# A change to a kernel

A Trainium2 kernel in Tile. Each change is traced through the code before it is run; then its result is given, and at the end why.

## The inputs

From the reference program:

~~~python
kernel_name = 'mk_cond_resid_d2_seqx_r2_c85c95'
~~~

The reference program's inputs, by name, type and shape:

~~~text
x: float32 [8, 512, 512]
cond_1024: float32 [8, 512]
L0_cond_base_layer: float32 [512, 512]
L0_cond_w1: float32 [512, 512]
L0_cond_b1: float32 [512]
L0_cond_w2: float32 [512, 8192]
L0_cond_b2: float32 [8192]
L0_cond_ln_g: float32 [512]
L0_cond_ln_b: float32 [512]
L1_cond_router_W: float32 [1024, 8]
L1_cond_router_bias: float32 [8]
L1_cond_w1: float32 [512, 1024]
L1_cond_w3: float32 [512, 1024]
L1_cond_w2: float32 [1024, 512]
L1_cond_W1e: float32 [8, 512, 512]
L1_cond_W2e: float32 [8, 512, 512]
~~~

## The kernel

This version passes the check below.

~~~python
from contextlib import ExitStack
import concourse.bass as bass
import concourse.tile as tile
from concourse import mybir
from concourse.masks import make_identity
from concourse._compat import with_exitstack
F32 = mybir.dt.float32
F16 = mybir.dt.float16
I32 = mybir.dt.int32
U32 = mybir.dt.uint32
AF = mybir.ActivationFunctionType
ALU = mybir.AluOpType
AX = mybir.AxisListType
P = 128
D = 512
NB = 8
NT = 32
NE = 8
HS = 1024
RANK = 8
NSLOT = 71
NST = 5
PRE = (0, 5, 3, 4, 1)
POST = (2, 6, 7)
LN_EPS = 1e-5
SX = 16.0
SBASE = 16.0
SXA = 64.0
SH = 64.0
SW = 1024.0
SZ = 4.0
SG = 0.25
PASSES = ((0, 0), (0, 1), (1, 0))
@with_exitstack
def cond_resid_kernel(
    ctx: ExitStack,
    tc: tile.TileContext,
    x: bass.AP,
    cond: bass.AP,
    base_layer: bass.AP,
    c_w1: bass.AP,
    c_b1: bass.AP,
    c_w2: bass.AP,
    c_b2: bass.AP,
    ln_g: bass.AP,
    ln_b: bass.AP,
    router_W: bass.AP,
    router_bias: bass.AP,
    s_w1: bass.AP,
    s_w3: bass.AP,
    s_w2: bass.AP,
    W1e: bass.AP,
    W2e: bass.AP,
    out: bass.AP,
):
    nc = tc.nc
    PSUM = bass.MemoryType.PSUM
    xf = x.flatten_outer_dims()
    cst = ctx.enter_context(tc.tile_pool(name="cst", bufs=1, side="left"))
    big = ctx.enter_context(tc.tile_pool(name="big", bufs=1, side="left"))
    dram = ctx.enter_context(tc.tile_pool(name="dram", bufs=1, space=bass.MemoryType.DRAM))
    ps = ctx.enter_context(tc.tile_pool(name="ps", bufs=1, space=PSUM))
    x2d = dram.tile([NT * P, 2 * D], F16, name="x2d")
    bd = dram.tile([NB * 4 * P, D], F32, name="bd")
    yd = dram.tile([NSLOT * P, D], F32, name="yd")
    def bank(tag, bufs, name, shape=(P, 512), dtype=F32):
        return ps.tile(list(shape), dtype, tag=tag, bufs=bufs, name=name)
    def split(hi, lo, src, scale, lo_engine=None):
        nc.scalar.activation(hi, src, AF.Copy, scale=scale)
        (lo_engine or nc.vector).scalar_tensor_tensor(lo, src, scale, hi, op0=ALU.mult, op1=ALU.subtract)
    identF = cst.tile([P, P], F32, name="identF")
    make_identity(nc, identF)
    bias8 = cst.tile([P, NE], F32, name="bias8")
    s_all = cst.tile([P, NT, NE], F32, name="s_all")
    r16 = cst.tile([P, 4, 16], F16, name="r16")
    tb = cst.tile([P, NB, NE], F32, name="tb")
    sl = cst.tile([P, 2, NT], U32, name="sl")
    gate = cst.tile([P, 2, NT], F32, name="gate")
    ids = cst.tile([P, NSLOT], U32, name="ids")
    eidx = cst.tile([1, NSLOT], I32, name="eidx")
    xt = big.tile([P, NB, 4, 2, 4, P], F16, name="xt")
    ws1 = big.tile([P, 2, 4, HS], F16, name="ws1")
    ws3 = big.tile([P, 2, 4, HS], F16, name="ws3")
    ws2 = big.tile([P, 2, 8, D], F16, name="ws2")
    wk = ctx.enter_context(tc.tile_pool(name="wk", bufs=1, side="left", reuse_waits="tile"))
    w2e = xt.rearrange("p e t h c m -> p e (t h c m)").rearrange("p e (h c o) -> p e h c o", h=2, c=4)
    room = [w[:, h].rearrange("p c n -> p (c n)")[:, k * 2048 : (k + 1) * 2048] for w in (ws1, ws3) for h in range(2) for k in range(2)]
    w2st, w2hl = room[:NST], [v.rearrange("p (h w) -> p h w", h=2) for v in room[NST:]]
    w2st = [v.bitcast(F32) for v in w2st]
    ws2v = ws2.rearrange("p a f o -> p (a f o)")
    xbp = ws2v[:, 0 : NB * 4 * 96].rearrange("p (b c m) -> p b c m", b=NB, c=4)
    y0a = ws2v[:, 4096:8192].bitcast(F32).rearrange("p (t o) -> p t o", t=4)
    def transposed(dst, src):
        nc.sync.dma_start_transpose(dst, src)
    def stile(tag, bufs, name, shape=(P, D), dtype=F32):
        return wk.tile(list(shape), dtype, tag=tag, bufs=bufs, name=name)
    def shared_blocks(blocks):
        prev = None
        def second(lo, hi):
            b, f, a, py, _ = prev
            for t in range(lo, hi):
                for i, (ha, hw) in enumerate(PASSES):
                    nc.tensor.matmul(
                        py[t],
                        a[:, ha, t * P : (t + 1) * P],
                        ws2[:, hw, f, :],
                        start=(f == 0 and i == 0),
                        stop=(f == 7 and i == 2),
                    )
        def finished():
            b, f, _, py, finish = prev
            if f == 7:
                for t in range(4):
                    finish(b, t, py[t])
        py = None
        for b, xsrc, finish in blocks:
            for f in range(8):
                pp = []
                for i, w in enumerate((ws1, ws3)):
                    pp.append(bank(("p1", "p3")[i], 1, f"pp{b}_{f}_{i}"))
                    n = 0
                    for c in range(4):
                        for hw, hx in PASSES:
                            nc.tensor.matmul(
                                pp[i],
                                w[:, hw, c, f * P : (f + 1) * P],
                                xsrc[:, :, hx, c, :],
                                start=(n == 0),
                                stop=(n == 11),
                            )
                            n += 1
                    yield b, f, i
                s = stile("s", 2, f"s{b}_{f}")
                nc.scalar.activation(s, pp[0], AF.Silu, scale=1.0 / SW)
                mark["dve"] = nc.vector.tensor_tensor(s, pp[1], s, op=ALU.mult)
                a = stile("aT", 2, f"a{b}_{f}", (P, 2, D), F16)
                split(a[:, 0, :], a[:, 1, :], s, SG / SW)
                if prev is not None:
                    second(0, 2)
                    yield b, f, 2
                    second(2, 4)
                    finished()
                    yield b, f, 3
                if f == 0:
                    py = [bank("py", 4, f"py{b}_{t}") for t in range(4)]
                prev = (b, f, a, py, finish)
        yield None
        second(0, 4)
        finished()
    mark = {}
    KS = 1.0 / (SG * SW * 3.0)
    spot = cst.tile([P, 1], F32, name="spot")
    def warm_table(func):
        nc.scalar.activation(spot, identF[:, 0:1], func)
    rest = {}
    def preload(b, t):
        if t < 4 and b != PRE[-1]:
            rest[b, t] = wtile("xg", 3, f"rest{b}_{t}", (P, 2 * D), F16)
            r0 = b * 512 + t * P
            nc.sync.dma_start(rest[b, t], x2d[r0 : r0 + P, :])
    def finish_pre(b, t, py):
        r0 = b * 512 + t * P
        acc = stile("fx", 3, f"facc{b}_{t}")
        if b == PRE[-1]:
            if t % 2:
                nc.scalar.activation(acc, py, AF.Copy, scale=KS)
            else:
                nc.vector.tensor_scalar_mul(acc, py, KS)
        else:
            xh = rest.pop((b, t))
            nc.vector.scalar_tensor_tensor(acc, py, KS, xh[:, 0:D], op0=ALU.mult, op1=ALU.add)
            nc.vector.tensor_tensor(acc, acc, xh[:, D : 2 * D], op=ALU.add)
            preload(b, t + 2)
        nc.sync.dma_start(bd[r0 : r0 + P, :], acc)
    with ExitStack() as c12:
        p12 = c12.enter_context(tc.tile_pool(name="p12", bufs=1, side="right", reuse_waits="tile"))
        identH = p12.tile([P, P], F16, name="identH")
        nc.vector.tensor_copy(identH, identF)
        y0r = p12.tile([P, 2, 4, D], F32, name="y0r")
        def y0_of(b, t):
            if b == 0:
                return y0a[:, t, :]
            if b < 3:
                return y0r[:, b - 1, t, :]
            return early(b + 3)[:, t, :]
        b1sb = p12.tile([P, 4], F32, name="b1sb")
        rwsb = p12.tile([P, 8, NE], F32, name="rwsb")
        b2sb = p12.tile([P, 2, 4, RANK], F32, name="b2sb")
        bw = p12.tile([P, 2, 4, D], F16, name="bw")
        def early(b):
            v = xt[:, b].rearrange("p t h c m -> p (t h c m)").bitcast(F32)
            return v.rearrange("p (c o) -> p c o", c=4)
        def base_weights(c):
            st = early(5)[:, c, :]
            nc.sync.dma_start(st, base_layer[c * P : (c + 1) * P, :])
            d = st[:, c * P : (c + 1) * P]
            nc.vector.scalar_tensor_tensor(d, identF, 2.0, d, op0=ALU.mult, op1=ALU.add)
            split(bw[:, 0, c, :], bw[:, 1, c, :], st, SBASE)
        def x_load(b, h):
            xs = p12.tile([P, 2, D], F32, tag="stg", bufs=4, name=f"xs{b}_{h}")
            r0 = b * 512 + h * 256
            nc.sync.dma_start(xs, xf[r0 : r0 + 256, :].rearrange("(t p) c -> p t c", p=P))
            return xs
        def x_turn(b, t, xs):
            pt = bank(("tr", "rs")[t % 2], 1, f"xp{b}_{t}", (P, 4, P))
            for c in range(4):
                nc.tensor.transpose(pt[:, c, :], xs[:, c * P : (c + 1) * P], identF)
            split(xt[:, b, t, 0], xt[:, b, t, 1], pt, SX)
        def x_block(b):
            for h in range(2):
                xs = x_load(b, h)
                for i in range(2):
                    x_turn(b, 2 * h + i, xs[:, i, :])
        def base_mm(po, b, t, stop):
            n = 0
            for c in range(4):
                for hx, hb in PASSES:
                    nc.tensor.matmul(
                        po,
                        xt[:, b, t, hx, c, :],
                        bw[:, hb, c, :],
                        start=(n == 0),
                        stop=(stop and n == 11),
                    )
                    n += 1
        def base_block(b):
            for t in range(4):
                po = bank(("p1", "p3")[t % 2], 1, f"pb{b}_{t}")
                base_mm(po, b, t, True)
                nc.scalar.activation(y0_of(b, t), po, AF.Copy, scale=1.0 / (SX * SBASE))
        ones8 = p12.tile([NB, P], F32, name="ones8")
        nc.vector.memset(ones8, 1.0)
        opening = c12.enter_context(ExitStack())
        opening.enter_context(
            tc.manual_schedule(engines={mybir.EngineType.DVE, mybir.EngineType.Activation})
        )
        cond_sb = p12.tile([NB, D], F32, tag="x2", bufs=2, name="cond_sb")
        gb = w2hl[-1][:NB].rearrange("p h w -> p (h w)").bitcast(F32).rearrange("p (a d) -> p a d", a=2)
        warm_table(AF.Sqrt)
        for t in range(4):
            xs = p12.tile([P, D], F32, tag="stg", bufs=4, name=f"xs0_{t}")
            nc.sync.dma_start(xs, xf[t * P : (t + 1) * P, :])
            base_weights(t)
            if t == 0:
                nc.sync.dma_start(cond_sb, cond)
                nc.sync.dma_start(gb[:, 0, :], ln_g[None, :].to_broadcast([NB, D]))
                nc.sync.dma_start(gb[:, 1, :], ln_b[None, :].to_broadcast([NB, D]))
            x_turn(0, t, xs)
            if t == 2:
                cT = p12.tile([P, 2, 4, NB], F32, name="cT")
                pct = bank("py", 4, "pct", (P, 2, 4, NB))
                for i, src in enumerate((ae, cond_sb)):
                    for c in range(4):
                        nc.tensor.transpose(pct[:, i, c, :], src[:, c * P : (c + 1) * P], identF[:NB, :NB])
                nc.vector.tensor_copy(cT, pct)
            if t == 1:
                stats = p12.tile([NB, 6], F32, name="stats")
                nc.vector.bn_stats(stats, cond_sb)
                mv = p12.tile([NB, 2], F32, name="mv")
                nc.vector.bn_aggr(mv, stats)
                ve = p12.tile([NB, 1], F32, name="ve")
                nc.vector.tensor_scalar_add(ve, mv[:, 1:2], LN_EPS)
                rec = p12.tile([NB, 1], F32, name="rec")
                nc.vector.reciprocal(rec, ve)
                rs0 = p12.tile([NB, 1], F32, name="rs0")
                nc.scalar.activation(rs0, rec, AF.Sqrt)
                warm_table(AF.Gelu)
                tn = p12.tile([NB, 1], F32, name="tn")
                nc.vector.tensor_mul(tn, rs0, rs0)
                nc.vector.tensor_mul(tn, tn, ve)
                nc.vector.tensor_scalar(tn, tn, -0.5, 1.5, op0=ALU.mult, op1=ALU.add)
                rs = p12.tile([NB, 1], F32, name="rs")
                nc.vector.tensor_mul(rs, rs0, tn)
                ae = p12.tile([NB, D], F32, tag="x2", bufs=2, name="ae")
                nc.vector.tensor_scalar(ae, cond_sb, mv[:, 0:1], rs, op0=ALU.subtract, op1=ALU.mult)
                nc.vector.tensor_mul(ae, ae, gb[:, 0, :])
                nc.vector.tensor_add(ae, ae, gb[:, 1, :])
        w1st = early(7)
        for h in range(2):
            nc.sync.dma_start(
                w1st[:, 2 * h : 2 * h + 2, :],
                c_w1[h * 256 : (h + 1) * 256, :].rearrange("(c p) j -> p c j", p=P),
            )
        with nc.allow_non_contiguous_dma(reason="small vectors"):
            nc.sync.dma_start(b1sb, c_b1.rearrange("(c p) -> p c", p=P))
        pht = bank("py", 4, "pht", (P, 4, NB))
        for j in range(4):
            for c in range(4):
                nc.tensor.matmul(
                    pht[:, j, :],
                    w1st[:, c, j * P : (j + 1) * P],
                    cT[:, 0, c, :],
                    start=(c == 0),
                    stop=(c == 3),
                )
        hF = p12.tile([P, 4, NB], F32, name="hF")
        opening.close()
        for j in range(4):
            nc.scalar.activation(hF[:, j, :], pht[:, j, :], AF.Gelu, bias=b1sb[:, j : j + 1])
        h16 = p12.tile([P, 4, 16], F16, name="h16")
        split(h16[:, :, 0:8], h16[:, :, 8:16], hF, SH)
        x_block(1)
        with nc.allow_non_contiguous_dma(reason="small vectors"):
            nc.sync.dma_start(rwsb, router_W.rearrange("(c p) e -> p c e", p=P))
            nc.sync.dma_start(b2sb, c_b2.rearrange("(a c p r) -> p a c r", a=2, p=P, r=RANK))
        nc.sync.dma_start(bias8, router_bias[None, :].to_broadcast([P, NE]))
        split(r16[:, :, 0:8], r16[:, :, 8:16], rwsb[:, 0:4, :], SW)
        ptl = bank("py", 4, "ptl", (NB, NE))
        for c in range(4):
            nc.tensor.matmul(
                ptl, cT[:, 1, c, :], rwsb[:, 4 + c, :], start=(c == 0), stop=(c == 3)
            )
        tl = p12.tile([NB, NE], F32, name="tl")
        nc.vector.tensor_copy(tl, ptl)
        tld = p12.tile([NB, NB, NE], F32, name="tld")
        nc.vector.tensor_tensor(
            tld,
            tl[:, None, :].to_broadcast([NB, NB, NE]),
            identF[:NB, :NB, None].to_broadcast([NB, NB, NE]),
            op=ALU.mult,
        )
        ptb = bank("py", 4, "ptb", (P, NB, NE))
        nc.tensor.matmul(ptb, ones8, tld, start=True, stop=True)
        nc.vector.tensor_copy(tb, ptb)
        pxw = [bank("py", 4, f"pxw{a}", (P, 4, RANK, 16)) for a in range(2)]
        xab = [p12.tile([P, 4 * RANK, NB], F32, tag="sz", bufs=6, name=f"xab{a}") for a in range(2)]
        xap = p12.tile([P, NB, 4, 96], F16, name="xap")
        nc.gpsimd.memset(xap.rearrange("p b c m -> p (b c m)").bitcast(F32), 0.0)
        nc.gpsimd.memset(xbp.rearrange("p b c m -> p (b c m)").bitcast(F32), 0.0)
        xbt = p12.tile([96, NB, D], F16, name="xbt")
        def w2_piece(n):
            a, ch, kc = n // 16, (n // 4) % 4, n % 4
            st, wh = w2st[n % NST], w2hl[n % (8 - NST)]
            c0 = a * 4096 + ch * 1024
            nc.sync.dma_start(st, c_w2[kc * P : (kc + 1) * P, c0 : c0 + 1024])
            split(wh[:, 0, :], wh[:, 1, :], st, SW)
            for r in range(RANK):
                for hw in range(2):
                    nc.tensor.matmul(
                        pxw[a][:, ch, r, :],
                        wh[:, hw, :].rearrange("p (d r) -> p r d", r=RANK)[:, r, :],
                        h16[:, kc, :],
                        start=(ch == 0 and kc == 0 and r == 0 and hw == 0),
                        stop=(ch == 3 and kc == 3 and r == RANK - 1 and hw == 1),
                        skip_group_check=True,
                    )
        def w2_end(a):
            xr = p12.tile([P, 4 * RANK, NB], F32, tag="x2", bufs=2, name=f"xr{a}")
            nc.vector.tensor_reduce(
                xr, pxw[a].rearrange("p c r (h b) -> p (c r) b h", h=2), AX.X, ALU.add
            )
            nc.vector.scalar_tensor_tensor(
                xab[a],
                xr,
                1.0 / (SH * SW),
                b2sb[:, a].rearrange("p c r -> p (c r)")[:, :, None].to_broadcast([P, 4 * RANK, NB]),
                op0=ALU.mult,
                op1=ALU.add,
            )
            v = xab[a].rearrange("p (c r) b -> p b c r", c=4)
            dst = (xap, xbp)[a]
            hi = dst[:, :, :, 0:8]
            nc.scalar.activation(hi, v, AF.Copy, scale=SXA)
            lo = dst[:, :, :, 8:16] if a == 0 else dst[:, :, :, 64:72]
            for c in range(4):
                nc.vector.scalar_tensor_tensor(
                    lo[:, :, c], v[:, :, c], SXA, hi[:, :, c], op0=ALU.mult, op1=ALU.subtract
                )
            if a == 0:
                for g in (32, 64):
                    nc.vector.tensor_copy(dst[:, :, :, g : g + 16], dst[:, :, :, 0:16])
            else:
                for g in (8, 32, 40):
                    nc.vector.tensor_copy(dst[:, :, :, g : g + 8], hi)
                nc.vector.tensor_copy(dst[:, :, :, 72:80], lo)
                for b in range(NB):
                    pt = bank(("tr", "rs")[b % 2], 1, f"xbtp{b}", (96, 4, P), F16)
                    for c in range(4):
                        nc.tensor.transpose(pt[:, c, :], xbp[:, b, c, :], identH)
                    nc.vector.tensor_copy(xbt[:, b, :], pt.rearrange("p c o -> p (c o)"))
        szs = {}
        def lowrank_z(b, tag="py", bufs=4):
            pz = bank(tag, bufs, f"pz{b}", (96, 512))
            n = 0
            for c in range(4):
                for hx in range(2):
                    nc.tensor.matmul(pz, xap[:, b, c, :], xt[:, b, :, hx, c, :], start=(n == 0), stop=(n == 7))
                    n += 1
            szs[b] = sz = p12.tile([96, 512], F16, tag="sz", bufs=6, name=f"sz{b}")
            k = SZ / (SX * SXA)
            nc.scalar.activation(sz, pz, AF.Copy, scale=k)
            nc.vector.scalar_tensor_tensor(
                sz[32:64, :], pz[32:64, :], k, sz[32:64, :], op0=ALU.mult, op1=ALU.subtract
            )
        for b in range(5):
            if b:
                x_block(b + 1)
            for n in range(8 * b - 1 if b else 0, 8 * b + 7):
                if n < 32:
                    w2_piece(n)
                    if n == 15:
                        w2_end(0)
                    if n == 31:
                        w2_end(1)
            base_block(b)
        lowrank_z(0)
        lowrank_z(5)
        def x2_tile(b, t, fused, tag="tr", po=None):
            if po is None:
                po = bank(tag, 1, f"pl{b}_{t}")
                if fused:
                    base_mm(po, b, t, False)
            nc.tensor.matmul(po, szs[b][:, t * P : (t + 1) * P], xbt[:, b, :], start=not fused, stop=True)
            xh = p12.tile([P, 2, D], F16, tag="x2h", bufs=3, name=f"x2h{b}_{t}")
            if fused:
                split(xh[:, 0, :], xh[:, 1, :], po, 1.0 / (SX * SBASE))
            else:
                x2 = p12.tile([P, D], F32, tag="x2", bufs=2, name=f"x2_{b}_{t}")
                nc.vector.scalar_tensor_tensor(
                    x2, po, 1.0 / (SZ * SXA), y0_of(b, t), op0=ALU.mult, op1=ALU.add
                )
                split(xh[:, 0, :], xh[:, 1, :], x2, 1.0)
            r0 = b * 512 + t * P
            xh = xh.rearrange("p h c -> p (h c)")
            transposed(xt[:, b, t].rearrange("p h c m -> p (h c) m"), xh)
            nc.sync.dma_start(x2d[r0 : r0 + P, :], xh)
        def scores(b, t):
            for c in range(4):
                for hx in range(2):
                    nc.tensor.matmul(
                        prt[:, b, t, :],
                        xt[:, b, t, hx, c, :],
                        r16[:, c, :],
                        start=(c == 0 and hx == 0),
                        stop=(c == 3 and hx == 1),
                    )
            if t == 3:
                lg = s_all[:, 4 * b : 4 * b + 4, :]
                nc.vector.tensor_reduce(
                    lg, prt[:, b].rearrange("p t (h e) -> p t e h", h=2), AX.X, ALU.add
                )
                nc.vector.scalar_tensor_tensor(
                    lg,
                    lg,
                    1.0 / SW,
                    tb[:, b : b + 1, :].to_broadcast([P, 4, NE]),
                    op0=ALU.mult,
                    op1=ALU.add,
                )
        def x_late(b, t):
            xs = p12.tile([P, D], F32, tag="stg", bufs=4, name=f"xs{b}_{t}")
            r0 = b * 512 + t * P
            nc.sync.dma_start(xs, xf[r0 : r0 + P, :])
            xh = p12.tile([P, 2, D], F16, tag="x2h", bufs=3, name=f"xh{b}_{t}")
            split(xh[:, 0, :], xh[:, 1, :], xs, SX)
            transposed(
                xt[:, b, t].rearrange("p h c m -> p (h c) m"), xh.rearrange("p h c -> p (h c)")
            )
        def load_shared(n):
            st = p12.tile([P, 1024], F32, tag="stg", bufs=4, name=f"wst{n}")
            if n < 8:
                w, dst, c = (s_w1, ws1, n) if n < 4 else (s_w3, ws3, n - 4)
                nc.sync.dma_start(st, w[c * P : (c + 1) * P, :])
                split(dst[:, 0, c, :], dst[:, 1, c, :], st, SW)
            else:
                f = 2 * (n - 8)
                sv = st.rearrange("p (f o) -> p f o", f=2)
                nc.sync.dma_start(
                    sv, s_w2[f * P : (f + 2) * P, :].rearrange("(f p) o -> p f o", p=P)
                )
                split(ws2[:, 0, f : f + 2, :], ws2[:, 1, f : f + 2, :], sv, SW)
        pls = [bank("py", 4, f"pl5_{t}") for t in range(2)]
        for t in range(2):
            base_mm(pls[t], 5, t, False)
        ctx.enter_context(tc.manual_schedule(engines={mybir.EngineType.PE}))
        for t in range(4):
            x2_tile(0, t, False, ("tr", "rs", "p1", "p3")[t])
        for n in range(12):
            load_shared(n)
        pls += [bank("py", 4, f"pl5_{t}") for t in range(2, 4)]
        for t in range(2, 4):
            base_mm(pls[t], 5, t, False)
        for t in range(4):
            x2_tile(5, t, True, po=pls[t])
        for b, tag in ((3, "tr"), (4, "rs"), (1, "p3"), (2, "tr")):
            lowrank_z(b, tag, 1)
        prt = bank("rs", 1, "prt", (P, NB, 4, 16))
        steps = []
        for b, fused in ((3, False), (4, False), (1, False), (2, False), (6, True), (7, True)):
            if fused:
                steps.append((lowrank_z, b, "tr", 1))
            steps += [(x2_tile, b, t, fused) for t in range(4)]
        late = [(x_late, b, t) for b in (6, 7) for t in range(4)]
        waiting = [(b, t) for b in (0, 5) for t in range(4)]
        fresh = []
        flow = shared_blocks([(b, xt[:, b], finish_pre) for b in PRE])
        for b, f, place in flow:
            if place == 0 and f > 0 or (f, place) == (0, 1) or f == 7:
                for w in waiting:
                    scores(*w)
                waiting, fresh = fresh, []
            if steps:
                step, *args = steps.pop(0)
                step(*args)
                if step is x2_tile:
                    fresh.append(args[:2])
            if len(steps) <= 17 and late:
                step, *args = late.pop(0)
                step(*args)
            if (f, place) == (7, 3):
                break
        for w in waiting + fresh:
            scores(*w)
    p3 = ctx.enter_context(tc.tile_pool(name="p3", bufs=1, side="right", reuse_waits="tile"))
    w1t = p3.tile([P, NE, 2, 4, D], F16, name="w1t")
    w1v = w1t.rearrange("p e h c o -> p e (h c o)")
    def wtile(tag, bufs, name, shape=(P, D), dtype=F32):
        return p3.tile(list(shape), dtype, tag=tag, bufs=bufs, name=name)
    def dispatch():
        spare = w1v[:, 6:8].rearrange("p e n -> p (e n)")
        A, B = (
            spare[:, n : n + 1024].bitcast(F32).rearrange("p (a n) -> p a n", a=2)
            for n in (5120, 6144)
        )
        C = spare[:, 7168:8192].rearrange("p (a n) -> p a n", a=4)
        made = [0]
        def scratch(n, dtype, c=w1v[:, 3]):
            k = n * (1 if dtype == F16 else 2)
            made[0] += k
            v = c[:, made[0] - k : made[0]]
            return v if dtype == F16 else v.bitcast(dtype)
        iotaI, tokI = scratch(P, I32), scratch(NT, I32)
        iotaF, tokF, iotaH = scratch(P, F32), scratch(NT, F32), scratch(P, F16)
        ones, tri = scratch(P, F16), scratch(P, F16)
        idf = scratch(2 * NT, F32).rearrange("p (t k) -> p t k", k=2)
        d8 = scratch(6 * NE, F32).rearrange("p (i e) -> p i e", e=NE)
        n8 = scratch(NE, I32)
        nc.gpsimd.iota(iotaI, pattern=[[1, P]], base=0, channel_multiplier=0)
        nc.gpsimd.iota(tokI, pattern=[[P, NT]], base=-2048, channel_multiplier=1)
        nc.vector.tensor_copy(iotaF, iotaI)
        nc.vector.tensor_copy(iotaH, iotaI)
        nc.vector.tensor_copy(tokF, tokI)
        nc.vector.memset(ones, 1.0)
        nc.gpsimd.affine_select(
            out=tri,
            in_=ones,
            compare_op=ALU.is_gt,
            fill=0.0,
            base=0,
            pattern=[[1, P]],
            channel_multiplier=-1,
        )
        cn, sc = A[:, 0, :], A[:, 1, :]
        slm, tmp = B[:, 0, :], B[:, 1, :]
        nc.scalar.activation(s_all, s_all, AF.Sigmoid)
        sel = A[:, 0, :].rearrange("p (t e) -> p t e", e=NE)
        nc.vector.tensor_tensor(
            sel, s_all, bias8[:, None, :].to_broadcast([P, NT, NE]), op=ALU.add
        )
        mx = A[:, 1, :].rearrange("p (t e) -> p t e", e=NE)
        ix = B[:, 0, :].rearrange("p (t e) -> p t e", e=NE).bitcast(U32)
        for t in range(NT):
            nc.vector.max(mx[:, t, :], sel[:, t, :])
            nc.vector.max_index(ix[:, t, :], mx[:, t, :], sel[:, t, :])
            if t % 8 == 7:
                yield
        nc.vector.tensor_copy(idf, ix[:, :, 0:2])
        te = lambda a: a.rearrange("p (t e) -> p t e", e=NE)
        et = lambda a: a.rearrange("p (e t) -> p e t", t=NT)
        for k in range(2):
            nc.vector.tensor_tensor(
                te(C[:, k, :]),
                iotaF[:, None, 0:NE].to_broadcast([P, NT, NE]),
                idf[:, :, k : k + 1].to_broadcast([P, NT, NE]),
                op=ALU.is_equal,
            )
        nc.vector.tensor_add(C[:, 2, :], C[:, 0, :], C[:, 1, :])
        for _ in range(4):
            yield
        pd = bank("tr", 1, "pd", (P, 2, 256))
        nc.tensor.matmul(pd[:, 0, :], tri, C[:, 2, :], start=True, stop=True)
        nc.tensor.matmul(pd[:, 1, :], ones, C[:, 2, :], start=True, stop=True)
        nc.vector.tensor_copy(et(cn), te(pd[:, 1, :]).rearrange("p t e -> p e t"))
        nc.vector.tensor_tensor_scan(sc, cn, cn, 0.0, op0=ALU.add, op1=ALU.max)
        yield
        send, ne, nt, tinc, adj = (d8[:, i, :] for i in range(5))
        nc.vector.tensor_copy(send, et(sc)[:, :, NT - 1])
        nc.vector.tensor_copy(ne[:, 0:1], send[:, 0:1])
        nc.vector.tensor_tensor(ne[:, 1:], send[:, 1:], send[:, : NE - 1], op=ALU.subtract)
        nc.vector.tensor_scalar_add(n8, ne, 127.0)
        nc.vector.tensor_single_scalar(n8, n8, 7, op=ALU.logical_shift_right)
        nc.vector.tensor_copy(nt, n8)
        nc.vector.tensor_tensor_scan(tinc, nt, nt, 0.0, op0=ALU.add, op1=ALU.max)
        nc.vector.tensor_tensor(adj, tinc, nt, op=ALU.subtract)
        nc.vector.scalar_tensor_tensor(adj, adj, 128.0, ne, op0=ALU.mult, op1=ALU.add)
        nc.vector.tensor_tensor(adj, adj, send, op=ALU.subtract)
        yield
        nc.vector.tensor_tensor(sc, sc, cn, op=ALU.subtract)
        nc.vector.tensor_tensor(
            et(sc), et(sc), adj[:, :, None].to_broadcast([P, NE, NT]), op=ALU.add
        )
        nc.vector.tensor_tensor(
            te(slm), te(pd[:, 0, :]), et(sc).rearrange("p e t -> p t e"), op=ALU.add
        )
        yield
        E = A.rearrange("p a (n k t) -> p (a n) k t", k=2, t=NT)
        slf, sk = E[:, 0], E[:, 1]
        qrf, den = E[:, 2:4], E[:, 4:6].rearrange("p a b t -> p (a b) t")
        qr = E[:, 6:8].bitcast(U32)
        for k in range(2):
            nc.vector.tensor_tensor(tmp, slm, C[:, k, :], op=ALU.mult)
            nc.vector.tensor_reduce(slf[:, k, :], te(tmp), AX.X, ALU.add)
        yield
        nc.vector.tensor_copy(sl, slf)
        nc.vector.tensor_single_scalar(qr[:, 0], sl, 7, op=ALU.logical_shift_right)
        nc.vector.tensor_single_scalar(qr[:, 1], sl, 127, op=ALU.bitwise_and)
        nc.vector.tensor_copy(qrf, qr)
        cmp = (
            B[0:1].rearrange("p a b -> p (a b)").bitcast(F16)[:, : NSLOT * NE]
        ).rearrange("p (j e) -> p j e", e=NE)
        nc.vector.tensor_tensor(
            cmp,
            iotaF[0:1, 0:NSLOT, None].to_broadcast([1, NSLOT, NE]),
            tinc[0:1, None, :].to_broadcast([1, NSLOT, NE]),
            op=ALU.is_ge,
        )
        ef = C[0:1, 3, :].bitcast(F32)[:, :NSLOT]
        nc.vector.tensor_reduce(ef, cmp, AX.X, ALU.add)
        nc.vector.tensor_scalar_min(eidx, ef, float(NE - 1))
        yield
        rt = w1v[:, 4:6].rearrange("p e (n m) -> p (e n) m", m=P)
        qt = spare[:, : 2 * NT * NSLOT]
        qt = qt.rearrange("p (n j) -> p n j", j=NSLOT)
        H = NT // 4
        for k in range(2):
            for i in range(4):
                n0, ts = k * NT + i * H, slice(i * H, (i + 1) * H)
                nc.vector.tensor_tensor(
                    rt[:, n0 : n0 + H],
                    iotaH[:, None, :].to_broadcast([P, H, P]),
                    qrf[:, 1, k, ts, None].to_broadcast([P, H, P]),
                    op=ALU.is_equal,
                )
                yield
                q = qt[:, n0 : n0 + H]
                nc.vector.tensor_tensor(
                    q,
                    iotaH[:, None, :NSLOT].to_broadcast([P, H, NSLOT]),
                    qrf[:, 0, k, ts, None].to_broadcast([P, H, NSLOT]),
                    op=ALU.is_equal,
                )
                nc.vector.tensor_tensor(
                    q, q, tokF[:, ts, None].to_broadcast([P, H, NSLOT]), op=ALU.mult
                )
                yield
        for k in range(2):
            nc.vector.tensor_tensor(
                tmp, s_all.rearrange("p t e -> p (t e)"), C[:, k, :], op=ALU.mult
            )
            nc.vector.tensor_reduce(sk[:, k, :], te(tmp), AX.X, ALU.add)
        yield
        nc.vector.tensor_add(den[:, 0], sk[:, 0], sk[:, 1])
        nc.vector.tensor_scalar_add(den[:, 1], den[:, 0], 1e-9)
        nc.vector.reciprocal(den[:, 2], den[:, 1])
        nc.vector.tensor_single_scalar(den[:, 1], den[:, 0], 1e-9, op=ALU.is_gt)
        nc.vector.tensor_scalar(den[:, 3], den[:, 1], -0.5, 0.5, op0=ALU.mult, op1=ALU.add)
        nc.vector.tensor_mul(den[:, 2], den[:, 2], den[:, 1])
        for k in range(2):
            nc.vector.tensor_mul(gate[:, k, :], sk[:, k, :], den[:, 2])
            nc.vector.tensor_add(gate[:, k, :], gate[:, k, :], den[:, 3])
        nc.vector.tensor_scalar_mul(gate, gate, 1.0 / 3.0)
        for _ in range(6):
            yield
        pa = bank("tr", 1, "pa", (P, NSLOT))
        for n in range(2 * NT):
            nc.tensor.matmul(pa, rt[:, n], qt[:, n], start=(n == 0), stop=(n == 2 * NT - 1))
        nc.vector.tensor_scalar_add(ids, pa, 2048.0)
    def load_expert(src, dst, e, c):
        st = wtile("hT", 4, f"est{e}_{c}")
        nc.sync.dma_start(st, src[e, c * P : (c + 1) * P, :])
        split(dst[:, e, 0, c, :], dst[:, e, 1, c, :], st, SW)
    xgs, xts = {}, {}
    def ex_gather(j):
        xgs[j] = wtile("xg", 3, f"xg{j}", (P, 2 * D), F16)
        nc.gpsimd.indirect_dma_start(
            out=xgs[j],
            out_offset=None,
            in_=x2d,
            in_offset=bass.IndirectOffsetOnAxis(ap=ids[:, j : j + 1], axis=0),
        )
    def ex_turn(j, xT):
        xts[j] = xT
        transposed(xT.rearrange("p h c m -> p (h c) m"), xgs.pop(j))
    sort = dispatch()
    loads = [(W1e, w1t, e, c) for e in range(3) for c in range(4)]
    loads += [(W2e, w2e, e, c) for e in POST for c in range(4)]
    tail = [(W1e, w1t, e, c) for e in range(3, NE) for c in range(4)]
    preload(PRE[0], 0)
    preload(PRE[0], 1)
    for at in flow:
        if at is None:
            break
        b, f, place = at
        if (b, f, place) == (PRE[-1], 7, 2):
            warm_table(AF.Gelu)
        if (b, f, place) == (PRE[-1], 6, 3):
            for j in range(2):
                ex_gather(j)
            ex_turn(0, wtile("hT", 4, "xgt0", (P, 2, 4, P), F16))
        if (f, place) == (7, 0):
            for t in range(2):
                preload(b, t)
        if next(sort, 0) == 0:
            loads += tail
            tail = []
        if f == 1 and place == 0 and b != PRE[0]:
            done = PRE[PRE.index(b) - 1]
            loads += [(W2e, w2e, done, c) for c in range(4)]
        if place in (1, 3) and loads:
            load_expert(*loads.pop(0))
    assert not tail
    loads += [(W2e, w2e, PRE[-1], c) for c in range(4)]
    while loads:
        load_expert(*loads.pop(0))
    def ex_mm(po, lhs, w, ev):
        n = 0
        for c in range(4):
            for hx, hw in PASSES:
                nc.tensor.matmul(
                    po,
                    lhs[:, hx, c, :],
                    w[:, bass.ds(ev, 1), hw, c, :].rearrange("p a o -> p (a o)"),
                    start=(n == 0),
                    stop=(n == 11),
                )
                n += 1
    LAG = 2
    hts, evs = {}, {}
    def ex_second(i):
        po = bank("py", 4, f"pe{i}")
        ex_mm(po, hts.pop(i), w2e, evs.pop(i))
        y = stile("s", 2, f"y{i}")
        nc.scalar.activation(y, po, AF.Copy, scale=1.0 / SW)
        nc.sync.dma_start(yd[i * P : (i + 1) * P, :], y)
    for j in range(NSLOT + LAG):
        if j + 2 < NSLOT:
            ex_gather(j + 2)
        if j + 1 < NSLOT:
            ex_turn(j + 1, stile("aT", 2, f"xgt{j + 1}", (P, 2, 4, P), F16))
        if j < NSLOT:
            evs[j] = nc.tensor.value_load(eidx[0:1, j : j + 1], min_val=0, max_val=NE - 1)
            ph = bank(("p1", "p3")[j % 2], 1, f"ph{j}")
            ex_mm(ph, xts.pop(j), w1t, evs[j])
            g = stile("s", 2, f"g{j}")
            nc.scalar.activation(g, ph, AF.Gelu, scale=1.0 / SW)
            hh = stile("fx", 3, f"hh{j}", (P, 2, D), F16)
            split(hh[:, 0, :], hh[:, 1, :], g, 1.0)
            hts[j] = wtile("hT", 4, f"ht{j}", (P, 2, 4, P), F16)
            transposed(
                hts[j].rearrange("p h c m -> p (h c) m"), hh.rearrange("p h c -> p (h c)")
            )
        if j == 0:
            for _ in flow:
                pass
        if j == NSLOT - 1:
            warm_table(AF.Silu)
        if j >= LAG:
            ex_second(j - LAG)
    np_ = len(POST)
    rows = w1v[:, np_:].rearrange("p e n -> p (e n)").bitcast(F32).rearrange(
        "p (n o) -> p n o", o=D
    )
    nrow = [0]
    def row():
        nrow[0] += 1
        return rows[:, 4 + (nrow[0] - 1) % (4 * (NE - np_) - 4), :]
    def fetch(n):
        ys = []
        if n // 4 in POST:
            acc = rows[:, n % 4, :]
        else:
            acc = row()
            nc.sync.dma_start(acc, bd[n * P : (n + 1) * P, :])
        if n // 4 in POST + PRE[-1:]:
            xh = row().bitcast(F16)
            nc.sync.dma_start(xh, x2d[n * P : (n + 1) * P, :])
            if n // 4 in POST:
                nc.gpsimd.tensor_tensor(acc, xh[:, 0:D], xh[:, D : 2 * D], op=ALU.add)
            else:
                nc.gpsimd.tensor_tensor(acc, acc, xh[:, 0:D], op=ALU.add)
                nc.gpsimd.tensor_tensor(acc, acc, xh[:, D : 2 * D], op=ALU.add)
        for k in range(2):
            y = row()
            nc.gpsimd.indirect_dma_start(
                out=y,
                out_offset=None,
                in_=yd,
                in_offset=bass.IndirectOffsetOnAxis(ap=sl[:, k, n : n + 1], axis=0),
            )
            ys.append(y)
        return n, acc, ys
    def add_experts(n, acc, ys):
        with tc.issue_after(mark["dve"].ins):
            for k in range(2):
                nc.vector.scalar_tensor_tensor(
                    acc, ys[k], gate[:, k, n : n + 1], acc, op0=ALU.mult, op1=ALU.add
                )
    def result(n, acc):
        nc.sync.dma_start(out[n * P : (n + 1) * P, :], acc)
    accs = {}
    def finish_post(b, t, py):
        n = b * 4 + t
        acc = accs.pop(n)
        nc.vector.scalar_tensor_tensor(acc, py, KS, acc, op0=ALU.mult, op1=ALU.add)
        result(n, acc)
    for i, b in enumerate(POST):
        for t in range(4):
            r0 = b * 512 + t * P
            transposed(
                w1v[:, i, t * 1024 : (t + 1) * 1024].rearrange("p (i m) -> p i m", m=P),
                x2d[r0 : r0 + P, :],
            )
    pre = [4 * b + t for b in PRE for t in range(4)]
    queue = pre[:6] + [4 * POST[0] + t for t in range(4)] + pre[6:14]
    queue += [4 * POST[1] + t for t in range(4)] + pre[14:]
    queue += [4 * POST[2] + t for t in range(4)]
    turned = [w1v[:, i].rearrange("p (t h c m) -> p t h c m", t=4, h=2, c=4) for i in range(3)]
    fetched = []
    places = 0
    for at in shared_blocks([(b, turned[i], finish_post) for i, b in enumerate(POST)]):
        if at is None:
            continue
        places += 1
        if places % 2 == 0 and queue and (len(queue) > 4 or places > 68):
            fetched.append(fetch(queue.pop(0)))
        if places % 2 == 1 and (len(fetched) > 3 or fetched and not queue):
            n, acc, ys = fetched.pop(0)
            add_experts(n, acc, ys)
            if n // 4 in POST:
                accs[n] = acc
            else:
                result(n, acc)
    assert not queue and not fetched
_INS = [
    "x",
    "cond_1024",
    "L0_cond_base_layer",
    "L0_cond_w1",
    "L0_cond_b1",
    "L0_cond_w2",
    "L0_cond_b2",
    "L0_cond_ln_g",
    "L0_cond_ln_b",
    "L1_cond_router_W",
    "L1_cond_router_bias",
    "L1_cond_w1",
    "L1_cond_w3",
    "L1_cond_w2",
    "L1_cond_W1e",
    "L1_cond_W2e",
]
_OUTS = [((NT * P, D), "float32")]
def kernel(**inputs):
    import numpy as _np
    import concourse.bacc as _bacc
    import concourse.tile as _tile
    from concourse import mybir as _mybir
    from concourse.bass_utils import run_bass_kernel_spmd as _run
    nc = _bacc.Bacc("TRN2", target_bir_lowering=False, num_devices=1)
    arrays, args = {}, []
    for name in _INS:
        a = _np.ascontiguousarray(inputs[name])
        arrays[f"in_{name}_dram"] = a
        args.append(
            nc.dram_tensor(
                f"in_{name}_dram", a.shape, _mybir.dt.from_np(a.dtype), kind="ExternalInput"
            ).ap()
        )
    for i, (shape, dtype) in enumerate(_OUTS):
        dt = _mybir.dt.from_np(_np.dtype(dtype))
        args.append(nc.dram_tensor(f"out_{i}_dram", shape, dt, kind="ExternalOutput").ap())
    with _tile.TileContext(nc) as tc:
        cond_resid_kernel(tc, *args)
    r = _run(nc, [arrays], core_ids=[0])
    return r.results[0]["out_0_dram"].reshape(NB, NT * P // NB, D)
~~~

## The check

Each version is built for the chip and then run in the instruction-level simulator with its race detector on. The run must end, and the outputs must be finite and agree with the reference within bounds. A version can fail by a data race, a semaphore race, a deadlock, NaN or inf, wrong values, a read of memory that it has not written, or a refusal by the build. The simulator fills memory that was never written with NaN and refuses most reads of bytes that still belong to an earlier tile. Tile gives a tile its slot at its first write; tiles of one tag take their slots in the order in which the code first writes them, while other ready work may be reordered; a deadlock over slots is found when the kernel is built.

## Change 1, to the kernel above

~~~diff
--- before.py
+++ after.py
@@ -19,6 +19,8 @@
 HS = 1024
 RANK = 8
 NSLOT = 71
+NFULL = 64
+WHERE = 65
 NST = 5
 PRE = (0, 5, 3, 4, 1)
 POST = (2, 6, 7)
@@ -77,7 +79,7 @@
     sl = cst.tile([P, 2, NT], U32, name="sl")
     gate = cst.tile([P, 2, NT], F32, name="gate")
     ids = cst.tile([P, NSLOT], U32, name="ids")
-    eidx = cst.tile([1, NSLOT], I32, name="eidx")
+    eidx = cst.tile([1, NSLOT + 1], I32, name="eidx")
     xt = big.tile([P, NB, 4, 2, 4, P], F16, name="xt")
     ws1 = big.tile([P, 2, 4, HS], F16, name="ws1")
     ws3 = big.tile([P, 2, 4, HS], F16, name="ws3")
@@ -327,6 +329,12 @@
         xap = p12.tile([P, NB, 4, 96], F16, name="xap")
         nc.gpsimd.memset(xap.rearrange("p b c m -> p (b c m)").bitcast(F32), 0.0)
         nc.gpsimd.memset(xbp.rearrange("p b c m -> p (b c m)").bitcast(F32), 0.0)
+        zero = xap.rearrange("p b c m -> p (b c m)").bitcast(F32).rearrange("p (n o) -> p n o", o=D)
+        for i in range(NFULL, NSLOT, 3):
+            n = min(3, NSLOT - i)
+            nc.sync.dma_start(
+                yd[i * P : (i + n) * P, :].rearrange("(n p) o -> p n o", p=P), zero[:, :n, :]
+            )
         xbt = p12.tile([96, NB, D], F16, name="xbt")
         def w2_piece(n):
             a, ch, kc = n // 16, (n // 4) % 4, n % 4
@@ -626,7 +634,8 @@
         )
         ef = C[0:1, 3, :].bitcast(F32)[:, :NSLOT]
         nc.vector.tensor_reduce(ef, cmp, AX.X, ALU.add)
-        nc.vector.tensor_scalar_min(eidx, ef, float(NE - 1))
+        nc.vector.tensor_scalar_min(eidx[:, :NSLOT], ef, float(NE - 1))
+        nc.vector.tensor_copy(eidx[:, NSLOT:], tinc[0:1, NE - 1 : NE])
         yield
         rt = w1v[:, 4:6].rearrange("p e (n m) -> p (e n) m", m=P)
         qt = spare[:, : 2 * NT * NSLOT]
@@ -742,30 +751,47 @@
         y = stile("s", 2, f"y{i}")
         nc.scalar.activation(y, po, AF.Copy, scale=1.0 / SW)
         nc.sync.dma_start(yd[i * P : (i + 1) * P, :], y)
-    for j in range(NSLOT + LAG):
-        if j + 2 < NSLOT:
-            ex_gather(j + 2)
-        if j + 1 < NSLOT:
-            ex_turn(j + 1, stile("aT", 2, f"xgt{j + 1}", (P, 2, 4, P), F16))
-        if j < NSLOT:
-            evs[j] = nc.tensor.value_load(eidx[0:1, j : j + 1], min_val=0, max_val=NE - 1)
-            ph = bank(("p1", "p3")[j % 2], 1, f"ph{j}")
-            ex_mm(ph, xts.pop(j), w1t, evs[j])
-            g = stile("s", 2, f"g{j}")
-            nc.scalar.activation(g, ph, AF.Gelu, scale=1.0 / SW)
-            hh = stile("fx", 3, f"hh{j}", (P, 2, D), F16)
-            split(hh[:, 0, :], hh[:, 1, :], g, 1.0)
-            hts[j] = wtile("hT", 4, f"ht{j}", (P, 2, 4, P), F16)
-            transposed(
-                hts[j].rearrange("p h c m -> p (h c) m"), hh.rearrange("p h c -> p (h c)")
-            )
-        if j == 0:
-            for _ in flow:
-                pass
-        if j == NSLOT - 1:
-            warm_table(AF.Silu)
-        if j >= LAG:
-            ex_second(j - LAG)
+    def ex_first(j):
+        evs[j] = nc.tensor.value_load(eidx[0:1, j : j + 1], min_val=0, max_val=NE - 1)
+        ph = bank(("p1", "p3")[j % 2], 1, f"ph{j}")
+        ex_mm(ph, xts.pop(j), w1t, evs[j])
+        g = stile("s", 2, f"g{j}")
+        nc.scalar.activation(g, ph, AF.Gelu, scale=1.0 / SW)
+        hh = stile("fx", 3, f"hh{j}", (P, 2, D), F16)
+        split(hh[:, 0, :], hh[:, 1, :], g, 1.0)
+        hts[j] = wtile("hT", 4, f"ht{j}", (P, 2, 4, P), F16)
+        transposed(
+            hts[j].rearrange("p h c m -> p (h c) m"), hh.rearrange("p h c -> p (h c)")
+        )
+    def ex_x(j):
+        ex_turn(j, stile("aT", 2, f"xgt{j}", (P, 2, 4, P), F16))
+    more = nc.values_load(eidx[0:1, NSLOT : NSLOT + 1], min_val=NFULL, max_val=NSLOT)
+    def ex_more():
+        with tc.If(more > NFULL):
+            for j in range(NFULL, NSLOT + LAG):
+                if j < NSLOT:
+                    ex_gather(j)
+                    ex_x(j)
+                    ex_first(j)
+                if j >= NFULL + LAG:
+                    ex_second(j - LAG)
+    with tc.manual_schedule(engines={mybir.EngineType.Pool}):
+        for j in range(NFULL + LAG):
+            if j + 2 < NFULL:
+                ex_gather(j + 2)
+            if j + 1 < NFULL:
+                ex_x(j + 1)
+            if j < NFULL:
+                ex_first(j)
+            if j == 0:
+                for _ in flow:
+                    pass
+            if j == NFULL - 1:
+                warm_table(AF.Silu)
+            if j >= LAG:
+                ex_second(j - LAG)
+            if j == WHERE:
+                ex_more()
     np_ = len(POST)
     rows = w1v[:, np_:].rearrange("p e n -> p (e n)").bitcast(F32).rearrange(
         "p (n o) -> p n o", o=D
~~~

### Trace

1. Hunks in order.
   - Constants `NFULL = 64`, `WHERE = 65`.
   - `eidx` grows from 71 to 72 int32.
   - Three sync DMAs copy zeros from `xap` into rows of `yd` for slots 64..70.
   - `tensor_scalar_min` now names `eidx[:, :NSLOT]`, and a `tensor_copy` puts `tinc[0:1, 7:8]` into column 71.
   - The expert loop is split into `ex_first`, `ex_x` and `ex_more`. The plain loop covers slots 0..63, and slots 64..70 run inside `tc.If(more > NFULL)`. `more` comes from `nc.values_load`, and the loop sits in a manual schedule of Pool. Tags touched: xg, aT, s, fx, hT, p1, p3, py.

2. `eidx`: 71 × 4 = 284 bytes becomes 288 bytes on one partition. Padded to 32 bytes, both are 288, so there is no growth.

3. Zero source. `xap` is [128, 8, 4, 96] F16, or 3072 halves = 1536 F32 = 3 × 512, so the view `"p (n o) -> p n o", o=D` is [128, 3, 512]. Trips: i=64, n=3 (slots 64-66); i=67, n=3 (67-69); i=70, n=min(3,1)=1 (slot 70). The destination `yd[i * P : (i + n) * P, :]` ends at 71 × 128, its exact size. Shapes match, both sides are F32, and dim 0 carries the partitions.

4. Are those bytes zero when they are read? `nc.gpsimd.memset(xap..., 0.0)` stands two lines above and covers the whole tile. The next writer of `xap` is `w2_end(0)`, reached at n == 15, later in the code. It writes the same named tile, so a write-after-read dependency on the DMAs is recorded. The memset-to-DMA read is a recorded dependency too.

5. The loop variables `i` and `n` are now locals of the kernel function. `w2_piece(n)` takes its own parameter, `lowrank_z` sets its own `n`, and later loops assign before use. No closure picks up a stale value.

6. Column 71 of `eidx`. `tinc` is the inclusive scan of tiles per expert, and element 7 is the total. It lives in `d8`, in the `w1v[:, 3]` scratch. The `W1e` experts from 3 up are loaded only through `tail`, added when `next(sort, 0) == 0`, after `dispatch` has ended. So the copy reads live data. An F32 to I32 copy on VectorE in SBUF is an ordinary cast of a small whole number.

7. Range given to `values_load`: 64..71. Assignments number 2 × 4096 = 8192. The sum of ceil(ne/128) is at least 8192/128 = 64 and at most (8192 + 8·127)/128 = 71.9, hence 71. Both bounds hold for any routing. `values_load` is traced after the `flow` loop in which `sort` was driven out (`assert not tail`), so `eidx` has its writer ahead of it.

8. Plain loop by hand. Before it, slots 0 and 1 are gathered and slot 0 is turned.
   - j=0: `ex_gather(2)`, `ex_x(1)`, `ex_first(0)`, then the rest of `flow`.
   - j=2: gather 4, turn 3, first 2, second 0.
   - j=61: gather 63, turn 62, first 61, second 59.
   - j=62: no gather, turn 63, first 62, second 60.
   - j=63: first 63, warm table, second 61.
   - j=64: second 62. j=65: second 63, then `ex_more()`, as `j == WHERE`; the range ends at 65.

   Every `hts`, `evs`, `xgs` and `xts` entry for 0..63 is popped by then.

9. Conditional loop, j=64..72.
   - j=64: gather 64, turn 64, first 64. j=65 likewise.
   - j=66: gather, turn, first 66, then `ex_second(64)`.
   - j=70: first 70, second 68. j=71: second 69. j=72: second 70.

   All seven slots run when any is needed. Slots beyond the total have `eidx` clamped to 7, and their `ids` are 0 + 2048, a valid token row, so the surplus work stays in bounds and finite.

10. Can slots starve inside the block? The xg tag has 3 buffers, and each gather is read by the turn on the next line. The aT tag has 2, each read by the next `ex_mm`. The hT tag has 4 with at most 3 live (j, j-1, j-2). The fx and s tags are consumed in turn. The block holds no tile whose reader stands outside it, and none of its tiles waits on a reader traced after it. No slot cycle appears.

11. Could pinning Pool's order deadlock? `ex_gather(j + 2)` needs the xg slot of j-1, freed by `ex_x(j - 1)`, traced one trip earlier. That needs the aT slot freed by `ex_mm` of j-3. At j=0, gather 2 goes into xg while the remaining `preload` users of xg were traced earlier and are consumed by `finish_pre` during `flow`; `finished()` for the last pre block does not read xg, since `b == PRE[-1]`. No Pool instruction waits on a later Pool instruction.

12. If the branch is not taken (total exactly 64), are rows 64.. read? `sl` points only at slots below the total, and the zero fill has written these rows anyway. If taken, `ex_second` overwrites the zeros. That is a DRAM write after write on the same tile `yd`, and the later gathers name `in_=yd`, so they depend on both. The Trainium skill says two DMAs are ordered only by a completion semaphore; Tile generates these from the recorded accesses, including across the conditional, which is scheduled as a unit.

13. After the block. The `transposed(w1v[:, i, ...])` and `fetch` writes reuse `w1t`, which is read inside the block through `bass.ds(ev, 1)`. They are the same tile, so a write-after-read dependency holds. `mark["dve"]` is set again by the post blocks before the first `add_experts` (place 7 at the earliest), so `issue_after` does not name an instruction inside the conditional. `warm_table(AF.Silu)` now precedes the Gelus inside the block. It writes only `spot`, and per the Trainium skill the compiler back end inserts a table load before any activation that needs one, so values are unaffected.

14. PSUM: `ph` alternates p1/p3 by j parity, 64 continuing after 63, and `pe` uses the four py banks. Accumulation groups start at n == 0, and each tile has its own bank.

15. Operands: `more > NFULL` is a comparison on a loaded value, as a conditional expects. Nesting the Pool manual schedule within the PE one is not decided by any printed line and is left aside.

16. Weighing. No certain fault was met. The riskiest new access is the gather from `yd` after a conditional write. It is closed by the zero-fill DMAs plus the shared `yd` tile, with the bounds 64..71 holding arithmetically. Remaining doubt lies in the builder's handling of slots and waits across the conditional. The forecast is a pass.

Verdict before the run: it passes the check (chance of passing: 79 in 100).

### Result

The version passed the check.

## Why change 1 passed

A near version deadlocked:

~~~text
DeadlockException: Deadlock detected!
Tile xg64_4850 (needed by I-4849, BassTileConditionalBlock from kernel.py::764) is waiting for a slot of tag 'xg' of pool 'p3' (bufs=3); only 1 of that tag's slots is held (by xg6_4798), but this control-flow block can't start until as many are free as its body uses.
If the tiles on a line above must be live at the same time, raise bufs= for their tag or give some of them another tag.
  line 901, in kernel: with _tile.TileContext(nc) as tc:
~~~

From that version to this one:

~~~diff
--- before.py
+++ after.py
@@ -21,5 +21,5 @@
 NSLOT = 71
 NFULL = 64
-WHERE = 4
+WHERE = 65
 NST = 5
 PRE = (0, 5, 3, 4, 1)
@@ -330,4 +330,10 @@
         nc.gpsimd.memset(xap.rearrange("p b c m -> p (b c m)").bitcast(F32), 0.0)
         nc.gpsimd.memset(xbp.rearrange("p b c m -> p (b c m)").bitcast(F32), 0.0)
+        zero = xap.rearrange("p b c m -> p (b c m)").bitcast(F32).rearrange("p (n o) -> p n o", o=D)
+        for i in range(NFULL, NSLOT, 3):
+            n = min(3, NSLOT - i)
+            nc.sync.dma_start(
+                yd[i * P : (i + n) * P, :].rearrange("(n p) o -> p n o", p=P), zero[:, :n, :]
+            )
         xbt = p12.tile([96, NB, D], F16, name="xbt")
         def w2_piece(n):
@@ -770,20 +776,21 @@
                 if j >= NFULL + LAG:
                     ex_second(j - LAG)
-    for j in range(NFULL + LAG):
-        if j + 2 < NFULL:
-            ex_gather(j + 2)
-        if j + 1 < NFULL:
-            ex_x(j + 1)
-        if j < NFULL:
-            ex_first(j)
-        if j == 0:
-            for _ in flow:
-                pass
-        if j == NFULL - 1:
-            warm_table(AF.Silu)
-        if j >= LAG:
-            ex_second(j - LAG)
-        if j == WHERE:
-            ex_more()
+    with tc.manual_schedule(engines={mybir.EngineType.Pool}):
+        for j in range(NFULL + LAG):
+            if j + 2 < NFULL:
+                ex_gather(j + 2)
+            if j + 1 < NFULL:
+                ex_x(j + 1)
+            if j < NFULL:
+                ex_first(j)
+            if j == 0:
+                for _ in flow:
+                    pass
+            if j == NFULL - 1:
+                warm_table(AF.Silu)
+            if j >= LAG:
+                ex_second(j - LAG)
+            if j == WHERE:
+                ex_more()
     np_ = len(POST)
     rows = w1v[:, np_:].rearrange("p e n -> p (e n)").bitcast(F32).rearrange(
~~~

The easiest place to break was the position of the conditional block. The message states the rule: the block "can't start until as many are free as its body uses". The body's seven `ex_gather` calls use all 3 xg slots.

With `WHERE = 4`, trip 4 runs `ex_gather(6)`, but its reader `ex_x(6)` comes in trip 5, after `ex_more()`. The message names that holder: "held (by xg6_4798)". Likely the cycle closes through tag aT: `xgt6` follows the block's aT tiles in code, tiles of one tag are first written in code order, and so `ex_x(6)` cannot free xg6 first.

`if j == WHERE:` with `WHERE = 65` closes this. The last plain gather is slot 63, read by `ex_x(63)` at j=62. The last hT tile is read by `ex_second(63)` at j=65, just before `ex_more()`. No slot of these tags waits for a reader behind the block.

The Pool manual schedule is meant to keep the loop's gathers in code order. The block is the last work inside its `with`, and `fetch` is called outside it, so the printed code does not show that it holds later Pool work behind the block. Its separate need, and that of the zero fill, is not run.

On a chip. No chip run of this version is shown, and a pass in the simulator leaves that open.

The trace in hindsight. The forecast was right. Steps 8 and 10 decided it: every entry for slots 0..63 is popped by j=65, and "none of its tiles waits on a reader traced after it". The block's start rule, which the message gives, is not stated there. Step 13 is false: "place 7 at the earliest". Fetches fall on places 2, 4, 6 and 8, and `len(fetched) > 3` first holds on odd place 9; `mark["dve"]` is set after place 2, so its conclusion stands. Step 11 is also off: `ex_x(j - 1)` is traced at trip j-2, two trips before `ex_gather(j + 2)` and not one; it still comes earlier, so the argument holds. The other numbers recount correctly, including 64..71 tiles and 288 bytes. Step 12 rested on a guess about tracking across the conditional, and step 15 left nested manual schedules open; the pass settles both for this build and simulator run.

To carry over. When a Tile conditional block is placed inside a software-pipelined loop, list for each tag its body uses the tiles written before it whose readers come after it. The block needs the slots for the tiles first written in its body free before it starts.
